# A change to a kernel

A Trainium2 kernel in raw Bass. Each change is traced through the code before it is run; then its result is given, and at the end why.

## The inputs

From the reference program:

~~~python
kernel_name = 'mk_adj_resnorm_d2_adj_r2_7dd7e8'
~~~

The reference program's inputs, by name, type and shape:

~~~text
x: float32 [64, 128, 128]
adj: float32 [64, 128, 128]
nodemask: float32 [64, 128]
L0_gnn_W1: float32 [5, 128, 256]
L0_gnn_b1: float32 [5, 256]
L0_gnn_W2: float32 [5, 256, 128]
L0_gnn_b2: float32 [5, 128]
L0_gnn_fusion_w: float32 [5]
L1_gnn_weight: float32 [5, 128, 128]
L1_gnn_w_ih: float32 [384, 128]
L1_gnn_w_hh: float32 [384, 128]
L1_gnn_b_ih: float32 [384]
L1_gnn_b_hh: float32 [384]
~~~

## The kernel

This version passes the check below. Parts that the changes do not touch are left out, as marked.

~~~python
import concourse.bass as bass
from concourse import mybir
from contextlib import ExitStack
B, N, D = 64, 128, 128
GROUPS = [list(range(25)), [0, 1, 2, 3, 4, 5, 6, 7, 8], [0, 9, 10, 11, 12, 13, 14],
          [6, 7, 8, 12, 13, 14], [3, 4, 5, 9, 10, 11]]
NG = len(GROUPS)
FN = 25
NP = 32
PACK = 128 // NP
HID = 256
HC = HID // 128
LAYERS = 5
GATES = 3 * D
EPS = 1e-5
CB = 16
CHUNKS = B // CB
SB = 4
SLOTS = CB // SB
COLS = SB * N
WINDOWS = LAYERS * SLOTS * CHUNKS
PER = LAYERS * SLOTS
TILES = [(0, 4, b) for b in range(0, CB, 4)] + [(1, 8, 0), (1, 8, 8)] + [(g, 16, 0) for g in (2, 3, 4)]
NT = len(TILES)
ROWS = [len(GROUPS[g]) * k for g, k, _ in TILES]
TA = [t for t in range(NT) if TILES[t][0] == 0]
TB = [t for t in range(NT) if TILES[t][0] != 0]
OFF = {}
for half in (TA, TB):
    at = 0
# ... lines 31 to 34 left out
def runs(nodes):
    out = []
    for i, v in enumerate(nodes):
        if out and v == out[-1][1] + out[-1][2]:
            out[-1][2] += 1
        else:
            out.append([i, v, 1])
    return [tuple(r) for r in out]
def visit_of(k):
    return (k // PER) * SLOTS + k % SLOTS
def layer_of(k):
    return (k % PER) // SLOTS
class Window:
    def __init__(self, k):
        self.k, self.sg, self.i, self.l, self.slot = k, k // PER, k % PER, layer_of(k), k % SLOTS
        self.prev, self.old = (k - 1) % SLOTS, (k - 2) % SLOTS
        self.turn = None if k < 1 else "step" if layer_of(k - 1) < LAYERS - 1 else "leave"
        self.out = None if k < 2 else "step" if layer_of(k - 2) < LAYERS - 1 else "leave"
        coming = visit_of(k + 2) if k + 2 < WINDOWS else B // SB
        self.enter = coming if layer_of(k + 2) == 0 and coming < B // SB else None
        self.feed = self.out == "step" or self.enter is not None
# ... lines 56 to 62 stand in the diff
    APPLY1 = {12: [(0, 0)], 13: [(0, 1)], 15: [(1, 0)], 16: [(1, 1), (2, 0)], 17: [(2, 1), (3, 0)], 18: [(3, 1)]}
    STATS2 = {3: 0, 4: 1, 6: 2, 7: 3}
    APPLY2 = {4: [(0, 0)], 5: [(0, 1)], 6: [(1, 0)], 7: [(1, 1)], 9: [(2, 0), (2, 1)], 10: [(3, 0)], 11: [(3, 1)]}
# ... lines 66 to 74 stand in the diff
    c = next_chunk(w)
    return None if c is None or w.i not in Plan.STATS1 else c * SLOTS + Plan.STATS1[w.i]
def apply1(w):
    c = w.sg if w.i < 2 else w.sg + 1
    return [] if c == 0 or c >= CHUNKS else [(c * SLOTS + j, HALVES[h]) for j, h in Plan.APPLY1.get(w.i, [])]
def stats2(w):
    return None if w.sg == 0 or w.i not in Plan.STATS2 else (w.sg - 1) * SLOTS + Plan.STATS2[w.i]
def apply2(w):
    return [] if w.sg == 0 else [((w.sg - 1) * SLOTS + j, HALVES[h]) for j, h in Plan.APPLY2.get(w.i, [])]
ALL_WINDOWS = [Window(k) for k in range(WINDOWS)]
def build(nc, x, adj, nodemask, W1, b1, W2, b2, fusion_w, weight, w_ih, w_hh, b_ih, b_hh, out):
    f32, f32r = mybir.dt.float32, mybir.dt.float32r
    ALU, ACT, AX = mybir.AluOpType, mybir.ActivationFunctionType, mybir.AxisListType
    ctx = ExitStack()
    with ctx:
        ctx.enter_context(nc.allow_non_contiguous_dma(reason="small rows of the adjacency"))
        def sb(name, shape, dt=f32):
            return ctx.enter_context(nc.sbuf_tensor(name, shape, dt))
# ... lines 93 to 105 stand in the diff
        ng = sb("ng", [128, 2, COLS])
        dg = sb("dg", [128, 2, COLS])
        wh = sb("wh", [128, 2, GATES], f32r)
        wf = sb("wf", [128, LAYERS, 2, GATES], f32r)
        ident = sb("ident", [128, 128])
        w1 = sb("w1", [128, NG, HID])
        w2 = sb("w2", [128, NG, HC, D])
        rows = sb("rows", [NG * HC + NG + 6, 128])
        biasc = sb("biasc", [128, NG * HC + NG + 6])
        maskr = sb("maskr", [B, N])
        maskc = sb("maskc", [128, B])
        gb = sb("gb", [128, 2])
        fw = sb("fw", [128, NG])
        fmx = sb("fmx", [128, 1])
        spare = sb("spare", [128, 1])
        euler = sb("euler", [128, NG])
        fsum = sb("fsum", [128, 1])
        fb2 = sb("fb2", [128, NG])
        ac = sb("ac", [128, CHUNKS, NT, FN])
# ... lines 125 to 132 left out
        minus_half = sb("minus_half", [128, NT])
        xt = sb("xt", [128, NT, D])
        s2 = sb("s2", [128, NT, D])
# ... lines 136 to 143 left out
        fused = sb("fused", [128, CB * NP])
# ... lines 145 to 147 left out
        wl = zg[:].rearrange("p o (l d) -> p (o l) d", d=D)[:, 0:LAYERS, :]
        wlt = cg[:].rearrange("p o (l d) -> p (o l) d", d=D)[:, 0:LAYERS, :]
        wit = ng[:, 0, 0:GATES]
        st1, ag1 = sb("st1", [128, SLOTS, SB, 6]), sb("ag1", [128, SLOTS, SB, 2])
# ... lines 152 to 159 stand in the diff
        BACK0 = (P[4], P[1], P[7], P[2])
        SHARED = dict(adj=(PL, PM), y=(PL, PM), ha=(PL, PM), hb=(PL, PM), s=(PL, PM, PL), o=(PM, PL), f=PM)
        def banks(c):
# ... lines 163 to 165 left out
        BI = NG * HC + NG
        bin_, bhn = biasc[:, BI + 2:BI + 3], biasc[:, BI + 5:BI + 6]
        wir_in, whr_in, fw_in, w_in, mask_in, wl_in, w1_in, w2_in, xt_in, xta_in, xt_pool_in, xa_in = map(sem, (
            "wir_in", "whr_in", "fw_in", "w_in", "mask_in", "wl_in", "w1_in", "w2_in", "xt_in", "xta_in", "xt_pool_in", "xa_in"))
        x0_in, a0_in = [sem(f"x0_in{h}") for h in range(2)], [sem(f"a0_in{h}") for h in range(2)]
        ac_in = [sem(f"ac{c}_in") for c in range(CHUNKS)]
        ac_act_in = sem("ac_act_in")
        ac_pool_in = [sem(f"ac{c}_pool_in") for c in range(2)]
        wit_ok, wlt_ok, table_ok, sub_ok, f0_ps, x0_ok, a0_ok = map(sem, (
            "wit_ok", "wlt_ok", "table_ok", "sub_ok", "f0_ps", "x0_ok", "a0_ok"))
        ident_ok, ac_zero, dve_c, pool_c, exp_ok = map(sem, ("ident_ok", "ac_zero", "dve_c", "pool_c", "exp_ok"))
        prep_t, prep_a, prep_f, prep_hi, prep_lo, fw_ok, b_ok = map(sem, (
            "prep_t", "prep_a", "prep_f", "prep_hi", "prep_lo", "fw_ok", "b_ok"))
        prep_c, deg_ok, pow_ok, am_ok, bda_ok, bdb_ok = map(sem, ("prep_c", "deg_ok", "pow_ok", "am_ok", "bda_ok", "bdb_ok"))
        t_ps, y_ps, h_ps, s_ps, o_ps, f_ps = map(sem, ("t_ps", "y_ps", "h_ps", "s_ps", "o_ps", "f_ps"))
        na_ok, nb_ok, ya_ok, yb_ok, ha_ok, hb0_ok, hb1_ok, sa_ok, sb_ok, oa_ok, ob_ok, x_ok, a_ok = map(sem, (
            "na_ok", "nb_ok", "ya_ok", "yb_ok", "ha_ok", "hb0_ok", "hb1_ok", "sa_ok", "sb_ok", "oa_ok", "ob_ok", "x_ok", "a_ok"))
        r_ps, i_ps, z_ps, T_ps, X_ps, F_ps, G_ps = map(sem, ("r_ps", "i_ps", "z_ps", "T_ps", "X_ps", "F_ps", "G_ps"))
        r_ok, z_ok, n_ok, t1_ok, c_ok, d_ok, e_ok, h_ok = map(sem, ("r_ok", "z_ok", "n_ok", "t1_ok", "c_ok", "d_ok", "e_ok", "h_ok"))
# ... lines 185 to 190 stand in the diff
        def tile_rows(dram, c, t):
            g, k, b0 = TILES[t]
            for i, v, n in runs(GROUPS[g]):
                yield i * k, n * k, dram[c * CB + b0:c * CB + b0 + k, v:v + n, :].rearrange("k n d -> n k d")
        def load_adj_rows(eng, c, tiles, done):
            for t in tiles:
                for r0, n, src in tile_rows(adj, c, t):
                    eng.dma_start(ac[r0:r0 + n, c, t, :], src[:, :, 0:FN]).then_inc(done, 16)
        def load_x_rows(eng, c, tiles, done):
# ... lines 200 to 211 stand in the diff
        def n_runs(tiles):
            return sum(len(runs(GROUPS[TILES[t][0]])) for t in tiles)
        SP_ADJ, ACT_ADJ, POOL_ADJ = TB[0:2] + TB[3:4] + TA[0:1], TB[2:3] + TA[1:2], TB[4:5] + TA[2:4]
        SP_ADJ1, POOL_ADJ1 = TA, TB
        XT_SP, XT_POOL = TB[0:3], TB[3:5]
        def gather_parts():
# ... lines 218 to 223 left out
            yield 2, 0, (rows_[:, :, 9:15], cols(2)[:, CB:].rearrange("p (n k) -> p k n", k=CB))
            yield 2, 1, (rows_[:, :, 0:1], cols(2)[:, 0:CB].rearrange("p (n k) -> p k n", k=CB))
# ... lines 226 to 231 left out
        def _(sp):
            sp.wait_ge(ac_zero, 1)
            load_adj_rows(sp, 0, SP_ADJ, ac_in[0])
            load_x_rows(sp, 0, TA, xta_in)
            load_x_rows(sp, 0, XT_SP, xt_in)
            sp.dma_start(w2[:], W2.rearrange("g (c h) d -> h g c d", c=HC)).then_inc(w2_in, 16)
            sp.wait_ge(ac_zero, 2)
# ... lines 239 to 253 stand in the diff
                sp.dma_start(out[b:b + SB, :, :].rearrange("b n d -> n b d"), xn[:, b:b + SB, :]).then_inc(out_ok, 16)
            for c in range(2, CHUNKS):
                sp.wait_ge(y_ps, 2 * c)
                load_x_rows(sp, c, range(NT), xt_in)
# ... lines 258 to 263 stand in the diff
        def counter(eng, signal):
            n = [0]
            def link(ins):
                n[0] += 1
                ins.then_inc(signal, 1)
                eng.wait_ge(signal, n[0])
            return link
        @block.gpsimd
        def _(pool):
            link = counter(pool, pool_c)
            nc.gpsimd.memset(ac[:, 0], 0.0).then_inc(ac_zero, 1)
            link(nc.gpsimd.memset(ident[:], 0.0))
# ... lines 276 to 281 stand in the diff
            load_x_rows(pool, 0, XT_POOL, xt_pool_in)
            def power(c):
                pool.wait_ge(deg_ok, c + 1)
                for some in (slice(0, len(TA)), slice(len(TA), NT)) if c == 0 else (slice(0, NT),):
                    nc.gpsimd.tensor_tensor(dinv[:, c, some], safe[:, some], minus_half[:, some], ALU.pow).then_inc(pow_ok, 1)
            def spread(c):
                pool.wait_ge(am_ok, c + 1)
                if c:
                    pool.wait_ge(t_ps, 2 * c)
                    a_t = am[0:ROWS[0], 0:4, :]
                    d = bda[0:ROWS[0], :].rearrange("p (a m k) -> p a m k", a=4, k=4)
                    nc.gpsimd.tensor_tensor(d, a_t.unsqueeze(3).to_broadcast([ROWS[0], 4, FN, 4]),
                                            ksel[4][0:ROWS[0], :].unsqueeze(1).unsqueeze(1).to_broadcast([ROWS[0], 4, FN, 4]),
                                            ALU.mult).then_inc(bda_ok, 1)
                for t0, nt, pieces in ((4, 2, [(0, 0, 1, 9)]), (6, 1, [(0, 0, 1, 1), (1, 9, 1, 6)]),
                                       (7, 1, [(0, 6, 2, 3)]), (8, 1, [(0, 3, 2, 3)])):
                    k, r, o = TILES[t0][1], ROWS[t0], OFF[t0]
                    a_t = am[0:r, t0:t0 + nt, :]
                    for i, v, s, n in pieces:
                        src = a_t[:, :, v:v + n] if s == 1 else a_t[:, 0, v:v + 12].rearrange("p (s m) -> p s m", s=2)[:, :, 0:n]
                        a = nt * s
                        d = bdb[0:r, o + i * k:o + i * k + a * n * k].rearrange("p (a m k) -> p a m k", a=a, k=k)
                        last = nc.gpsimd.tensor_tensor(
                            d, src.unsqueeze(3).to_broadcast([r, a, n, k]),
                            ksel[k][0:r, :].unsqueeze(1).unsqueeze(1).to_broadcast([r, a, n, k]), ALU.mult)
                    last.then_inc(bdb_ok, 1)
            def ones(visit):
# ... lines 309 to 317 stand in the diff
                    pool.wait_ge(ob_ok, (NG - 1) * c + g)
# ... lines 319 to 324 stand in the diff
                for q in HALVES[1]:
                    xq = xn[:, visit * SB + q, :]
                    last = nc.gpsimd.tensor_scalar(xq, xq, rs1[:, o, q:q + 1], nm1[:, o, q:q + 1], ALU.mult, ALU.add)
                last.then_inc(ln1_pool, 1)
            def deviation(ag, rs, nm, done, visit):
                nc.gpsimd.tensor_scalar(rs, ag[:, :, 1], EPS, 1.0, ALU.add, ALU.mult).then_inc(done, 1)
                nc.gpsimd.tensor_scalar(nm, ag[:, :, 0], -1.0, 0.0, ALU.mult, ALU.add).then_inc(done, 1)
                pool.wait_ge(done, 3 * visit + 1)
                nc.gpsimd.tensor_tensor(rs, rs, minus_half[:, 0:SB], ALU.pow).then_inc(done, 1)
                pool.wait_ge(done, 3 * visit + 3)
# ... lines 335 to 347 left out
            load_adj_rows(pool, 1, POOL_ADJ1, ac_pool_in[1])
# ... lines 349 to 357 left out
            norm1(2)
            power(1)
            for w in ALL_WINDOWS:
# ... lines 361 to 366 stand in the diff
                    deviation1(3)
                    norm1(3)
                if w.k == 1:
                    spread(1)
                if stats1(w) is not None:
                    deviation1(stats1(w))
                if stats2(w) is not None:
                    deviation2(stats2(w))
                if c is not None and w.i in Plan.ONES:
                    ones(c * SLOTS + Plan.ONES[w.i])
                if w.sg + 2 < CHUNKS and w.i == Plan.POWER:
                    power(w.sg + 2)
                if w.sg + 2 < CHUNKS and w.i == Plan.SPREAD:
                    spread(w.sg + 2)
            for visit in range((CHUNKS - 1) * SLOTS, B // SB):
                deviation2(visit)
        @block.scalar
        def _(act):
# ... lines 385 to 389 left out
            def load_rows(r0, src):
                act.dma_start(rows[r0:r0 + src.shape[0], :], src).then_inc(w_in, 16)
            def high_weights(l):
                act.wait_ge(prep_f, l + 1)
                nc.scalar.copy(wf[:, l, 0, :], P[WF_BANKS[l]][:, 0:GATES]).then_inc(prep_hi, 1)
            def adjacency(c):
                act.wait_ge(t_ps, 2 * c + 1)
                bank = banks(c)["adj"][0]
                for t in TA:
                    r, o = ROWS[t], OFF[t]
                    nc.scalar.activation(na[0:r, o:o + r], bank[0:r, o:o + r], ACT.Identity,
                                         scale=dinv[0:r, c, t:t + 1]).then_inc(na_ok, 1)
            def neighbours(c):
                act.wait_ge(y_ps, 2 * c + 1)
                nc.scalar.copy(ya[:], banks(c)["y"][0][:, 0:COLS_A]).then_inc(ya_ok, 1)
# ... lines 405 to 414 left out
            def second_a(c):
                act.wait_ge(s_ps, 3 * c + 1)
                nc.scalar.copy(s2[0:ROWS[0], 0:4, :],
                               banks(c)["s"][0][0:ROWS[0], :].rearrange("p (t d) -> p t d", t=4)).then_inc(sa_ok, 1)
# ... lines 419 to 423 left out
            def output_b(c):
                act.wait_ge(o_ps, 2 * c + 2)
                for g in range(1, NG):
                    a, b = group_cols(g)
                    nc.scalar.activation(part[:, a:b], banks(c)["o"][1][:, a:b], ACT.Relu, bias=fb2[:, g:g + 1],
                                         scale=fw[:, g:g + 1]).then_inc(ob_ok, 1)
            def norm1(visit, some=EVERY):
# ... lines 431 to 436 left out
                if SB - 1 in some or visit < SLOTS:
                    last.then_inc(ln1_ok, 1)
# ... lines 439 to 450 left out
            nc.scalar.copy(wit, P[0][:, 0:GATES]).then_inc(wit_ok, 1)
            act.wait_ge(prep_t, 2)
            nc.scalar.copy(wlt[:, 0:4, :], P[2][:].rearrange("p (l d) -> p l d", l=4))
            nc.scalar.copy(wlt[:, 4, :], P[3][:, GATES:512]).then_inc(wlt_ok, 1)
# ... lines 455 to 457 left out
            load_rows(NG * HC, b2)
            high_weights(1)
            load_rows(NG * HC + NG, b_ih.rearrange("(c h) -> c h", h=128))
            load_rows(NG * HC + NG + 3, b_hh.rearrange("(c h) -> c h", h=128))
            high_weights(2)
            high_weights(3)
            adjacency(0)
            neighbours(0)
            act.wait_ge(prep_t, 4)
            nc.scalar.copy(biasc[:], P[3][:, 128:128 + NG * HC + NG + 6]).then_inc(prep_a, 1)
            act.wait_ge(prep_t, 3)
            nc.scalar.copy(wh[:, 0, :], P[1][:, 0:GATES]).then_inc(prep_hi, 1)
# ... lines 470 to 473 left out
            act.wait_ge(b_ok, 1)
            output_a(0)
            output_b(0)
# ... lines 477 to 493 stand in the diff
            aggregated(0, PG)
            state(0, PL)
            high_state(1, PM)
            for w in ALL_WINDOWS:
# ... lines 498 to 506 stand in the diff
                    if w.i == Plan.HB:
                        hidden_b1(c)
                    if w.i == Plan.SA:
                        second_a(c)
                    if w.i == Plan.OA:
                        output_a(c)
                    if w.i == Plan.OB:
# ... lines 514 to 522 stand in the diff
                nc.scalar.activation(rg[:, p, :], PR[:], ACT.Sigmoid, bias=gb[:, 0:1]).then_inc(r_ok, 1)
                for visit, some in apply1(w):
# ... lines 525 to 533 stand in the diff
                if k in (1, 2):
                    state(k + 1, PL)
                act.wait_ge(z_ps, k + 1)
                nc.scalar.activation(zg[:, p, :], PZ[:], ACT.Sigmoid, bias=gb[:, 1:2]).then_inc(z_ok, 1)
                if k == 0:
                    aggregated(1, PT)
                act.wait_ge(c_ok, k + 1)
                nc.scalar.activation(ng[:, p, :], cg[:, p, :], ACT.Tanh, bias=bin_).then_inc(n_ok, 1)
                if k == 1:
                    aggregated(2, PG)
                    norm1(3, HALVES[0])
                if k == 2:
                    aggregated(3, PT)
                if w.feed and k >= 2:
                    aggregated(k + 2, PG)
                if w.turn == "step":
                    act.wait_ge(h_ok, k)
                    nc.scalar.copy(hhi[:, w.prev, :], hT[:, w.prev, :]).then_inc(hi_ok, 1)
# ... lines 552 to 554 left out
        def _(dve):
            link = counter(dve, dve_c)
            TT, TS, STT = nc.vector.tensor_tensor, nc.vector.tensor_scalar, nc.vector.scalar_tensor_tensor
# ... lines 558 to 560 left out
            dve.wait_ge(ident_ok, 1)
# ... lines 562 to 569 left out
            def degrees(c):
# ... lines 571 to 573 left out
                if c == 0:
                    dve.wait_ge(ac_in[c], 16 * n_runs(SP_ADJ))
                    dve.wait_ge(ac_act_in, 16 * n_runs(ACT_ADJ))
                    dve.wait_ge(ac_pool_in[c], 16 * n_runs(POOL_ADJ))
                elif c == 1:
                    dve.wait_ge(ac_in[c], 16 * n_runs(SP_ADJ1))
                    dve.wait_ge(ac_pool_in[c], 16 * n_runs(POOL_ADJ1))
                else:
                    dve.wait_ge(ac_in[c], 16 * n_runs(range(NT)))
# ... lines 583 to 586 left out
                TT(flat, flat, unit[:].rearrange("p t m -> p (t m)"), ALU.add).then_inc(prep_c, 1)
# ... lines 588 to 590 left out
                STT(safe[:], deg[:], 0.0, deg[:], ALU.is_equal, ALU.add).then_inc(deg_ok, 1)
                TS(zero[:], deg[:], 0.0, None, ALU.not_equal).then_inc(prep_c, 1)
            def scaled(c):
                dve.wait_ge(pow_ok, c + 2)
                dve.wait_ge(prep_c, 5 * c - (c > 0) + 4)
                TT(dinv[:, c, :], dinv[:, c, :], zero[:], ALU.mult).then_inc(prep_c, 1)
                dve.wait_ge(prep_c, 5 * c - (c > 0) + 5)
                TT(am[:], am[:], dinv[:, c, :].unsqueeze(2).to_broadcast(am[:].shape), ALU.mult).then_inc(am_ok, 1)
            def scaled_part(tiles):
                part_ = slice(tiles[0], tiles[-1] + 1)
                dve.wait_ge(pow_ok, 1 if tiles is TA else 2)
# ... lines 602 to 611 left out
            def adjacency(c):
                dve.wait_ge(t_ps, 2 * c + 2)
                for t in TB:
                    r, o = ROWS[t], OFF[t]
                    TS(nb[0:r, o:o + r], banks(c)["adj"][1][0:r, o:o + r], dinv[0:r, c, t:t + 1], None,
                       ALU.mult).then_inc(nb_ok, 1)
# ... lines 618 to 626 left out
            def second_b1(c):
                dve.wait_ge(s_ps, 3 * c + 2)
                nc.vector.tensor_copy(s2[0:ROWS[4], 4:6, :], banks(c)["s"][1][0:ROWS[4], 0:256].rearrange("p (t d) -> p t d", t=2)).then_inc(sb_ok, 1)
            def second_b2(c):
                dve.wait_ge(s_ps, 3 * c + 3)
                bank = banks(c)["s"][2]
                nc.vector.tensor_copy(s2[0:ROWS[6], 6, :], bank[0:ROWS[6], 0:128])
                nc.vector.tensor_copy(s2[0:ROWS[7], 7:9, :], bank[0:ROWS[7], 128:384].rearrange("p (t d) -> p t d", t=2)).then_inc(sb_ok, 1)
            def gather(c):
                dve.wait_ge(oa_ok, c + 1)
                for g, done, (into, these) in gather_parts():
                    dve.wait_ge(ob_ok, (NG - 1) * c + g)
                    if done:
                        dve.wait_ge(gathered, ADDS * c + done)
                    TT(into, into, these, ALU.add).then_inc(gathered, 1)
            def add_visit(visit):
                dve.wait_ge(x0_in[visit // 2], 16)
                dve.wait_ge(f0_ps, visit + 1)
                xv = xn[0:FN, visit * SB:(visit + 1) * SB, :].rearrange("p b d -> p (b d)")
                TT(xv, xv, BACK0[visit][0:FN, :], ALU.add).then_inc(x0_ok, 1)
# ... lines 647 to 655 stand in the diff
                for q in some:
                    rows_q = banks(c)["f"][q * NP:q * NP + FN, :].rearrange("p (t d) -> p t d", d=D)
                    TT(xc[:, lo:hi, q, :], xc[:, lo:hi, q, :], rows_q[:, lo:hi, :], ALU.add).then_inc(x_ok, 1)
            def norm1(visit):
# ... lines 660 to 662 left out
                else:
                    dve.wait_ge(x_ok, 2 * PACK * (visit // SLOTS - 1) + (PACK if visit % SLOTS == 0 else 2 * PACK))
                for q in EVERY:
                    last = nc.vector.bn_stats(st1[:, o, q, :], xn[:, visit * SB + q, :])
# ... lines 667 to 671 left out
            def low_weights(l):
                dve.wait_ge(prep_hi, l + 1 if l < 4 else l + 2)
                TT(wf[:, l, 1, :], P[WF_BANKS[l]][:, 0:GATES], wf[:, l, 0, :], ALU.subtract).then_inc(prep_lo, 1)
            def half_norm1(visit, some):
                o = visit % SLOTS
                dve.wait_ge(ln1_rs, visit + 1)
                for q in some:
                    xq = xn[:, visit * SB + q, :]
                    last = TS(xq, xq, rs1[:, o, q:q + 1], nm1[:, o, q:q + 1], ALU.mult, ALU.add)
                last.then_inc(ln1_dve, 1)
            def lo_state(m, source=None):
                dve.wait_ge(hi_ok, made(m))
                TT(hlo[:, m % SLOTS, :], hT[:, m % SLOTS, :] if source is None else source[:], hhi[:, m % SLOTS, :],
# ... lines 685 to 691 stand in the diff
                TT(dg[:, p, :], zg[:, p, :], dg[:, p, :], ALU.mult).then_inc(e_ok, 1)
                dve.wait_ge(e_ok, k)
                TT(hT[:, s, :], ng[:, p, :], dg[:, p, :], ALU.add).then_inc(h_ok, 1)
            def leave(visit, bank):
                dve.wait_ge(F_ps, visit + 1)
                for q in EVERY:
                    b = visit * SB + q
                    last = STT(xn[:, b, :], bank[:, q * D:(q + 1) * D], maskc[:, b:b + 1], xn[:, b, :], ALU.mult, ALU.add)
                last.then_inc(sum_ok, 1)
            def norm2(visit):
                o = visit % SLOTS
                dve.wait_ge(sum_ok, visit + 1)
                for q in EVERY:
                    last = nc.vector.bn_stats(st2[:, o, q, :], xn[:, visit * SB + q, :])
# ... lines 706 to 722 left out
            TT(wh[:, 1, :], P[1][:, 0:GATES], wh[:, 0, :], ALU.subtract).then_inc(prep_lo, 1)
            dve.wait_ge(fw_in, 16)
            link(nc.vector.tensor_reduce(fmx[:], fw[:], AX.X, ALU.max, negate=True))
            TS(fw[:], fw[:], fmx[:], None, ALU.add).then_inc(sub_ok, 1)
# ... lines 727 to 736 left out
            TT(fb2[:], biasc[:, NG * HC:BI], fw[:], ALU.mult).then_inc(b_ok, 1)
# ... lines 738 to 747 left out
            lo_state(0, PL)
            dve.wait_ge(prep_a, 2)
            low_weights(4)
            lo_neighbours(0, PG)
            norm1(2)
            ones(1)
            lo_state(1, PM)
            degrees(1)
            for w in ALL_WINDOWS:
# ... lines 757 to 765 stand in the diff
                    if w.i == Plan.SA:
                        second_b1(c)
                    if w.i == Plan.SB:
                        second_b2(c)
                    if w.i == Plan.BACK:
                        add(c, True)
                    if w.i in Plan.REST:
                        add(c, False, range(2) if w.i == Plan.REST[0] else range(2, PACK))
                if w.out == "leave":
                    leave(w.left, PT)
                if stats1(w) is not None:
                    norm1(stats1(w))
                if stats2(w) is not None:
                    norm2(stats2(w))
                if w.sg + 2 < CHUNKS and w.i == Plan.DEGREES:
                    degrees(w.sg + 2)
                if k and ALL_WINDOWS[k - 1].turn == "step":
# ... lines 783 to 788 stand in the diff
                dve.wait_ge(t1_ok, k + 1)
                TT(cg[:, p, :], cg[:, p, :], PI[:], ALU.add).then_inc(c_ok, 1)
                if w.turn:
                    end_step(k, w.prev)
                if k == 0:
                    lo_neighbours(1, PT)
                    norm1(3)
                if k == 1:
                    lo_neighbours(2, PG)
# ... lines 798 to 807 stand in the diff
            norm2(final - 3)
            leave(final - 1, PT)
            norm2(final - 2)
            end_step(WINDOWS, SLOTS - 1)
            norm2(final - 1)
            leave(final, PL)
            norm2(final)
        @block.tensor
        def _(pe):
            MM, TR = nc.tensor.matmul, nc.tensor.transpose
            pe.wait_ge(ident_ok, 1)
            def fused_weights(l):
                MM(P[WF_BANKS[l]][:, 0:GATES], wlt[:, l, :], wit, start=True, stop=True).then_inc(prep_f, 1)
            def turn_adjacency(c, t):
                half, bd, bank = (0, bda, banks(c)["adj"][0]) if t in TA else (1, bdb, banks(c)["adj"][1])
                r, o = ROWS[t], OFF[t]
                return TR(bank[0:r, o:o + r], bd[0:r, o:o + r], ident[0:r, 0:r])
            def adjacency(c):
                pe.wait_ge(bda_ok, len(TA) + c)
                for t in TA:
                    last = turn_adjacency(c, t)
                last.then_inc(t_ps, 1)
                pe.wait_ge(bdb_ok, 4 * c + 4)
                for t in TB:
                    last = turn_adjacency(c, t)
                last.then_inc(t_ps, 1)
# ... lines 834 to 852 left out
            def neighbours(c):
                pe.wait_ge(xta_in, 16 * n_runs(TA))
                if c:
                    pe.wait_ge(xt_in, 16 * (n_runs(XT_SP) + n_runs(range(NT)) * c))
                for half, nn, bank, ready in ((TA, na, banks(c)["y"][0], na_ok), (TB, nb, banks(c)["y"][1], nb_ok)):
# ... lines 858 to 861 left out
                    if c:
                        pe.wait_ge(ready, len(half) * (c + 1))
# ... lines 864 to 869 left out
            def hidden_a(c):
# ... lines 871 to 873 left out
                for h in range(HC):
                    MM(banks(c)["ha"][h][:, 0:COLS_A], w1[:, 0, h * 128:(h + 1) * 128], ya[:], start=True, stop=True).then_inc(h_ps, 1)
# ... lines 876 to 939 left out
            TR(P[3][:, GATES:512], wl[:, 4, :], ident[:]).then_inc(prep_t, 1)
# ... lines 941 to 953 left out
            TR(P[3][:, 128:128 + nr], rows[:], ident[0:nr, 0:nr]).then_inc(prep_t, 1)
# ... lines 955 to 966 left out
            TR(P[3][:, GATES:GATES + B], maskr[:], ident[0:B, 0:B])
            fused_weights(4)
            stay_warm(8, P[4])
# ... lines 970 to 973 left out
            for _ in range(12):
                MM(PR[:, 0:128], wh[:, 0, 0:128], wh[:, 0, 128:256], start=True, stop=True)
            def turn(bank, src):
                for q in range(SB):
                    last = TR(bank[:, q * 128:(q + 1) * 128], src(q), ident[:])
                return last
# ... lines 980 to 986 stand in the diff
                MM(bank[:], w[:, 0, cols], xhi, start=start, stop=False)
                MM(bank[:], w[:, 0, cols], xlo, start=False, stop=False)
                return MM(bank[:], w[:, 1, cols], xhi, start=False, stop=stop)
            def entering(visit):
                return lambda q: xn[:, visit * SB + q, :]
            def enter(visit, bank):
                pe.wait_ge(ln1_ok, visit + 1)
                if visit in (1, 2, 3):
                    pe.wait_ge(ln1_pool, visit)
                if visit == 0:
                    pe.wait_ge(ln1_dve, 1)
                turn(bank, entering(visit)).then_inc(X_ps, 1)
            enter(0, PL)
            pe.wait_ge(a0_ok, 1)
            aggregate(0, PG, entering(0))
            for w in ALL_WINDOWS:
                k, s = w.k, w.slot
                xhi, xlo = hhi[:, s, :], hlo[:, s, :]
                pe.wait_ge(hi_ok, made(k))
                if k == 0:
                    pe.wait_ge(x0_ok, SLOTS)
                    gates = ((PR, 0), (PH, 2), (PZ, 1))
                    for bank, g in gates:
                        MM(bank[:], wh[:, 0, g * D:(g + 1) * D], xhi, start=True, stop=False)
                        MM(bank[:], wh[:, 1, g * D:(g + 1) * D], xhi, start=False, stop=False)
                    pe.wait_ge(lo_ok, 1)
                    for bank, g in gates:
                        MM(bank[:], wh[:, 0, g * D:(g + 1) * D], xlo, start=False, stop=bank is PH)
                else:
                    pe.wait_ge(lo_ok, made(k))
                    pe.wait_ge(r_ok, k)
                    product(PR, wh, 0, xhi, xlo, True, False)
                    pe.wait_ge(t1_ok, k)
                    product(PH, wh, 2, xhi, xlo, True, True)
                    pe.wait_ge(z_ok, k)
# ... lines 1022 to 1032 stand in the diff
                        hidden_a(c)
                    if w.i == Plan.HB:
                        hidden_b(c)
                    if w.i == Plan.SA:
                        second_a(c)
                        second_b1(c)
                    if w.i == Plan.SB:
                        second_b2(c)
                    if w.i == Plan.OA:
                        output_a(c)
                    if w.i == Plan.OB:
                        output_b(c)
                    if w.i == Plan.BACK:
                        back(c)
                if k == 0:
                    enter(1, PM)
                if k in (1, 2):
                    pe.wait_ge(hT_ok, 2 * k - 1)
                    enter(k + 1, PL)
                if k == 3:
                    pe.wait_ge(glo_ok, 4)
                if w.out:
                    pe.wait_ge(h_ok, k - 1)
# ... lines 1056 to 1069 stand in the diff
                    pe.wait_ge(c_ok, k)
                product(PI, wl_now, 2, xhi, xlo, True, True).then_inc(i_ps, 1)
                product(PZ, wl_now, 1, xhi, xlo, False, True).then_inc(z_ps, 1)
                if k == 0:
                    pe.wait_ge(a0_ok, 2)
                    pe.wait_ge(prep_lo, 6)
                    aggregate(1, PT, entering(1))
                if k == 1:
                    pe.wait_ge(glo_ok, 1)
                    pe.wait_ge(a_ok, 1)
                    aggregate(2, PG, entering(2))
                if k == 2:
                    pe.wait_ge(nat_ok, 1)
                    pe.wait_ge(a_ok, 2)
                    aggregate(3, PT, entering(3))
                if w.feed and k >= 2:
# ... lines 1086 to 1098 stand in the diff
                    pe.wait_ge(sum_ok, visit_of(k - 1) + 1)
                turn(bank, lambda q: hT[:, k % SLOTS, q * 128:(q + 1) * 128]).then_inc(F_ps, 1)
_INS = ["x", "adj", "nodemask", "L0_gnn_W1", "L0_gnn_b1", "L0_gnn_W2", "L0_gnn_b2", "L0_gnn_fusion_w",
        "L1_gnn_weight", "L1_gnn_w_ih", "L1_gnn_w_hh", "L1_gnn_b_ih", "L1_gnn_b_hh"]
def kernel(**inputs):
# ... lines 1104 to 1109 left out
    for name in _INS:
        a = _np.ascontiguousarray(inputs[name])
        arrays[f"in_{name}_dram"] = a
        args.append(nc.dram_tensor(f"in_{name}_dram", a.shape, _mybir.dt.from_np(a.dtype), kind="ExternalInput").ap())
    args.append(nc.dram_tensor("out_0_dram", (B, N, D), _mybir.dt.float32, kind="ExternalOutput").ap())
# ... lines 1115 to 1117 left out
~~~

## The check

Each version is built for the chip and then run in the instruction-level simulator with its race detector on. The run must end, and the outputs must be finite and agree with the reference within bounds. A version can fail by a data race, a semaphore race, a deadlock, NaN or inf, wrong values, a read of memory that it has not written, or a refusal by the build. The simulator fills memory that was never written with NaN and refuses most reads of bytes that still belong to an earlier tile.

## Change 1, to the kernel above

~~~diff
--- before.py
+++ after.py
@@ -56,7 +56,7 @@
         self.left = visit_of(k - 2) if self.out == "leave" else None
         self.turned = None if self.out != "step" else (k - 2) // PER * (PER - SLOTS) + (k - 2) % PER
 class Plan:
-    ADJ, Y, HA, HB, SA, SB, OA, OB, GATHER, BACK, REST = 2, 3, 4, 5, 6, 7, 7, 8, 9, 10, (12, 13)
+    Y, HA, HB, SA, SB, OA, OB, GATHER, BACK, REST = 3, 4, 5, 6, 7, 7, 8, 9, 10, (12, 13)
     DEGREES, POWER, SCALED, SPREAD = 8, 10, 11, 12
     ONES = {2: 0, 5: 1, 11: 2, 13: 3}
     STATS1 = {11: 0, 14: 1, 15: 2, 16: 3}
@@ -66,9 +66,11 @@
 HALVES = (range(SB // 2), range(SB // 2, SB))
 EVERY = range(SB)
 def made(k):
-    return SLOTS + 1 if k == SLOTS - 1 else SLOTS if k == SLOTS else k + 1
-def adjacency_in(c):
-    return Plan.Y if c == 1 else Plan.ADJ
+    return k + 2 if k % PER == SLOTS - 1 else k if k % PER == SLOTS else k + 1
+def first_window(visit):
+    return visit // SLOTS * PER + visit % SLOTS
+def coming_in(k):
+    return ALL_WINDOWS[k].enter if 2 <= k < WINDOWS else None
 def next_chunk(w):
     return w.sg + 1 if w.sg + 1 < CHUNKS else None
 def stats1(w):
@@ -93,13 +95,15 @@
         def sem(name):
             return ctx.enter_context(nc.semaphore(name))
         xn = sb("xn", [128, B, D])
-        an = sb("an", [128, B, N])
+        an = sb("an", [128, B + 1, N], f32r)
+        raw = sb("raw", [128, CB, N])
         hT = sb("hT", [128, SLOTS, COLS])
         hhi = sb("hhi", [128, SLOTS, COLS], f32r)
         hlo = sb("hlo", [128, SLOTS, COLS], f32r)
-        nat = sb("nat", [128, SLOTS, SB, D])
-        ghi = sb("ghi", [128, SLOTS, COLS], f32r)
-        glo = sb("glo", [128, SLOTS, COLS], f32r)
+        nat = sb("nat", [128, SB, D])
+        er = sb("er", [128, 2, 2, SB, D], f32r)
+        ghi = sb("ghi", [128, 2, COLS], f32r)
+        glo = sb("glo", [128, 2, COLS], f32r)
         rg = sb("rg", [128, 2, COLS])
         zg = sb("zg", [128, 2, COLS])
         cg = sb("cg", [128, 2, COLS])
@@ -152,8 +156,15 @@
         rs1, nm1 = sb("rs1", [128, SLOTS, SB]), sb("nm1", [128, SLOTS, SB])
         st2, ag2 = sb("st2", [128, SLOTS, SB, 6]), sb("ag2", [128, SLOTS, SB, 2])
         rs2, nm2 = sb("rs2", [128, SLOTS, SB]), sb("nm2", [128, SLOTS, SB])
-        P = [ctx.enter_context(nc.psum_tensor(f"p{i}", [128, 512], f32)) for i in range(8)]
+        P = [ctx.enter_context(nc.psum_tensor(f"p{i}", [128, 512], f32)) for i in range(5)]
+        PGL = ctx.enter_context(nc.psum_tensor("pgl", [128, 2 * 512], f32))
+        P += [PGL[:, 0:512], PGL[:, 512:1024]]
+        P.append(ctx.enter_context(nc.psum_tensor("p7", [128, 512], f32)))
         PR, PH, PZ, PI, PT, PG, PL, PM = P
+        both = PGL[:].rearrange("p (q o n) -> p q o n", q=SB, o=2)
+        SUMS, STATE = both[:, :, 0, :], both[:, :, 1, :]
+        def by_graph(ap):
+            return ap.rearrange("p (q n) -> p q n", q=SB)
         WF_BANKS = (3, 4, 6, 7, 3)
         ALONE = dict(adj=(P[0], P[2]), y=(P[5], P[4]), ha=(P[0], P[2]), hb=(P[5], P[3]), s=(P[4], P[1], P[0]),
                      o=(P[2], P[5]))
@@ -185,6 +196,7 @@
         hi_ok, lo_ok, nat_ok, ghi_ok, glo_ok = map(sem, ("hi_ok", "lo_ok", "nat_ok", "ghi_ok", "glo_ok"))
         bn1, ln1_st, ln1_rs, ln1_ok, sum_ok, bn2, ln2_st, ln2_rs, ln2_ok, out_ok = map(sem, (
             "bn1", "ln1_st", "ln1_rs", "ln1_ok", "sum_ok", "bn2", "ln2_st", "ln2_rs", "ln2_ok", "out_ok"))
+        ehi_ok, elo_ok, raw_in = sem("ehi_ok"), sem("elo_ok"), sem("raw_in")
         gathered, dev1, dev2, ln1_dve, ln1_pool, hT_ok = map(sem, (
             "gathered", "dev1", "dev2", "ln1_dve", "ln1_pool", "hT_ok"))
         block = ctx.enter_context(nc.Block())
@@ -200,12 +212,15 @@
             for t in tiles:
                 for r0, n, src in tile_rows(x, c, t):
                     eng.dma_start(xt[r0:r0 + n, t, :], src).then_inc(done, 16)
-        def load_half(eng, dst, src, b, done):
-            eng.dma_start(dst[:, b:b + CB // 2, :], src[b:b + CB // 2, :, :].rearrange("b n d -> n b d")).then_inc(done, 16)
+        def load_half(eng, dst, src, b, done, at=None):
+            at = b if at is None else at
+            eng.dma_start(dst[:, at:at + CB // 2, :], src[b:b + CB // 2, :, :].rearrange("b n d -> n b d")).then_inc(done, 16)
         def load_chunk(eng, c):
-            for dst, src in ((xn, x), (an, adj)):
-                for b in (c * CB, c * CB + CB // 2):
-                    load_half(eng, dst, src, b, xa_in)
+            for b in (c * CB, c * CB + CB // 2):
+                load_half(eng, xn, x, b, xa_in)
+        def load_graphs(eng, c):
+            for at in (0, CB // 2):
+                load_half(eng, raw, adj, c * CB + at, raw_in, at)
         def group_cols(g):
             mine = [t for t in TB if TILES[t][0] == g]
             return OFF[mine[0]], OFF[mine[-1]] + ROWS[mine[-1]]
@@ -239,15 +254,17 @@
             load_adj_rows(sp, 1, SP_ADJ1, ac_in[1])
             for h in range(2):
                 load_half(sp, xn, x, h * CB // 2, x0_in[h])
-                load_half(sp, an, adj, h * CB // 2, a0_in[h])
+                load_half(sp, raw, adj, h * CB // 2, a0_in[h])
             sp.wait_ge(y_ps, 2)
             load_x_rows(sp, 1, range(NT), xt_in)
-            for c in range(1, CHUNKS):
-                if c >= 2:
-                    sp.wait_ge(xa_in, 64 * (c - 1))
+            load_chunk(sp, 1)
+            sp.wait_ge(a0_ok, 2)
+            sp.wait_ge(a_ok, 2)
+            load_graphs(sp, 1)
+            for c in range(2, CHUNKS):
+                sp.wait_ge(xa_in, 32 * (c - 1))
                 load_chunk(sp, c)
-                if c >= 2:
-                    load_adj_rows(sp, c, range(NT), ac_in[c])
+                load_adj_rows(sp, c, range(NT), ac_in[c])
             def leave(visit):
                 sp.wait_ge(ln2_ok, visit + 1)
                 b = visit * SB
@@ -258,6 +275,8 @@
                 if c == 3:
                     for slot in range(SLOTS):
                         leave(slot)
+                sp.wait_ge(a_ok, SLOTS * c - 2)
+                load_graphs(sp, c)
             for visit in range(SLOTS, B // SB):
                 leave(visit)
             sp.wait_ge(out_ok, 16 * (B // SB))
@@ -276,6 +295,8 @@
             nc.gpsimd.affine_select(out=ident[:], in_=ident[:], compare_op=ALU.not_equal, fill=1.0, base=0,
                                     pattern=[[-1, 128]], channel_multiplier=1).then_inc(ident_ok, 1)
             load_adj_rows(pool, 0, POOL_ADJ, ac_pool_in[0])
+            pool.wait_ge(ident_ok, 1)
+            nc.gpsimd.tensor_copy(an[:, B, :], ident[:])
             nc.gpsimd.memset(euler[:], 2.718281828459045)
             link(nc.gpsimd.memset(minus_half[:], -0.5))
             pool.dma_start(fw[:], fusion_w.partition_broadcast(128)).then_inc(fw_in, 16)
@@ -309,9 +330,9 @@
                 if visit < SLOTS:
                     pool.wait_ge(a0_in[visit // 2], 16)
                 else:
-                    pool.wait_ge(xa_in, 64 * (visit // SLOTS))
+                    pool.wait_ge(raw_in, 32 * (visit // SLOTS))
                 ab = an[:, visit * SB:(visit + 1) * SB, :]
-                nc.gpsimd.tensor_scalar(ab, ab, 0.0, 0.0, ALU.is_equal, ALU.is_equal).then_inc(a_ok, 1)
+                nc.gpsimd.tensor_scalar(ab, raw[:, visit % SLOTS * SB:(visit % SLOTS + 1) * SB, :], 0.0, 0.0, ALU.is_equal, ALU.is_equal).then_inc(a_ok, 1)
             def gather(c):
                 pool.wait_ge(oa_ok, c + 1)
                 for g, done, (into, these) in gather_parts():
@@ -319,6 +340,12 @@
                     if done:
                         pool.wait_ge(gathered, ADDS * c + done)
                     nc.gpsimd.tensor_tensor(into, into, these, ALU.add).then_inc(gathered, 1)
+            def low_rows(k):
+                visit = ALL_WINDOWS[k].enter
+                pool.wait_ge(ehi_ok, visit - SLOTS + 1)
+                pool.wait_ge(G_ps, k + 1)
+                nc.gpsimd.tensor_tensor(er[:, visit % 2, 1], xn[:, visit * SB:(visit + 1) * SB, :], er[:, visit % 2, 0],
+                                        ALU.subtract).then_inc(elo_ok, 1)
             def norm1(visit):
                 o = visit % SLOTS
                 pool.wait_ge(ln1_rs, visit + 1)
@@ -361,6 +388,8 @@
                 c = next_chunk(w)
                 if c is not None and w.i == Plan.GATHER:
                     gather(c)
+                if coming_in(w.k) is not None:
+                    low_rows(w.k)
                 pool.wait_ge(n_ok, w.k + 1)
                 nc.gpsimd.tensor_tensor(dg[:, w.k % 2, :], hT[:, w.slot, :], ng[:, w.k % 2, :], ALU.subtract).then_inc(d_ok, 1)
                 if w.k == 0:
@@ -477,17 +506,24 @@
             high_weights(4)
             nc.scalar.copy(maskc[:], P[3][:, GATES:GATES + B]).then_inc(prep_a, 1)
             def high_state(visit, bank):
-                act.wait_ge(X_ps, visit + 1)
-                nc.scalar.copy(hhi[:, visit % SLOTS, :], bank[:]).then_inc(hi_ok, 1)
+                if visit < SLOTS:
+                    act.wait_ge(X_ps, visit + 1)
+                    nc.scalar.copy(hhi[:, visit % SLOTS, :], bank[:]).then_inc(hi_ok, 1)
+                else:
+                    act.wait_ge(G_ps, first_window(visit) + 1)
+                    nc.scalar.copy(by_graph(hhi[:, visit % SLOTS, :]), STATE).then_inc(hi_ok, 1)
             def state(visit, bank):
                 if visit < SLOTS:
                     act.wait_ge(lo_ok, made(visit))
+                    nc.scalar.copy(hT[:, visit % SLOTS, :], bank[:]).then_inc(hT_ok, 1)
                 else:
-                    act.wait_ge(X_ps, visit + 1)
-                nc.scalar.copy(hT[:, visit % SLOTS, :], bank[:]).then_inc(hT_ok, 1)
+                    nc.scalar.copy(by_graph(hT[:, visit % SLOTS, :]), STATE).then_inc(hT_ok, 1)
             def aggregated(m, bank):
                 act.wait_ge(G_ps, m + 1)
-                nc.scalar.copy(ghi[:, m % SLOTS, :], bank[:]).then_inc(ghi_ok, 1)
+                if coming_in(m - 2) is None:
+                    nc.scalar.copy(ghi[:, m % 2, :], bank[:]).then_inc(ghi_ok, 1)
+                else:
+                    nc.scalar.copy(by_graph(ghi[:, m % 2, :]), SUMS).then_inc(ghi_ok, 1)
             norm1(0, HALVES[0])
             high_state(0, PL)
             norm1(1, HALVES[0])
@@ -498,9 +534,8 @@
                 k, s, p = w.k, w.slot, w.k % 2
                 c = next_chunk(w)
                 if c is not None:
-                    if w.i == adjacency_in(c):
+                    if w.i == Plan.Y:
                         adjacency(c)
-                    if w.i == Plan.Y:
                         neighbours(c)
                     if w.i == Plan.HA:
                         hidden_a(c)
@@ -514,9 +549,11 @@
                         output_b(c)
                 if k == 2:
                     high_state(3, PL)
+                if coming_in(k - 1) is not None:
+                    high_state(coming_in(k - 1), None)
                 if w.out == "step":
                     act.wait_ge(T_ps, w.turned + 1)
-                    nc.scalar.copy(nat[:, w.old], PT[:].rearrange("p (b d) -> p b d", b=SB)).then_inc(nat_ok, 1)
+                    nc.scalar.copy(nat[:], PT[:].rearrange("p (b d) -> p b d", b=SB)).then_inc(nat_ok, 1)
                 if k == 1:
                     high_state(2, PL)
                 act.wait_ge(r_ps, k + 1)
@@ -525,9 +562,8 @@
                     norm1(visit, some)
                 for visit, some in apply2(w):
                     norm2(visit, some)
-                if w.enter is not None and k >= 2:
-                    state(w.enter, PL)
-                    high_state(w.enter, PL)
+                if coming_in(k - 1) is not None:
+                    state(coming_in(k - 1), None)
                 if k == 0:
                     state(1, PM)
                     norm1(2, HALVES[0])
@@ -647,9 +683,9 @@
             def ones(visit):
                 dve.wait_ge(a0_in[visit // 2], 16)
                 ab = an[:, visit * SB:(visit + 1) * SB, :]
-                TS(ab, ab, 0.0, 0.0, ALU.is_equal, ALU.is_equal).then_inc(a0_ok, 1)
+                TS(ab, raw[:, visit * SB:(visit + 1) * SB, :], 0.0, 0.0, ALU.is_equal, ALU.is_equal).then_inc(a0_ok, 1)
             def add(c, first, some=range(PACK)):
-                dve.wait_ge(xa_in, 64 * c)
+                dve.wait_ge(xa_in, 32 * c)
                 dve.wait_ge(f_ps, c)
                 lo, hi = (0, 1) if first else (1, CB // PACK)
                 xc = xn[0:FN, c * CB:(c + 1) * CB, :].rearrange("p (t k) d -> p t k d", k=PACK)
@@ -685,7 +721,18 @@
                    ALU.subtract).then_inc(lo_ok, 1)
             def lo_neighbours(m, bank):
                 dve.wait_ge(ghi_ok, m + 1)
-                TT(glo[:, m % SLOTS, :], bank[:], ghi[:, m % SLOTS, :], ALU.subtract).then_inc(glo_ok, 1)
+                if coming_in(m - 2) is None:
+                    TT(glo[:, m % 2, :], bank[:], ghi[:, m % 2, :], ALU.subtract).then_inc(glo_ok, 1)
+                else:
+                    TT(by_graph(glo[:, m % 2, :]), SUMS, by_graph(ghi[:, m % 2, :]), ALU.subtract).then_inc(glo_ok, 1)
+            def lo_entering(m):
+                dve.wait_ge(hi_ok, made(m))
+                TT(by_graph(hlo[:, m % SLOTS, :]), STATE, by_graph(hhi[:, m % SLOTS, :]), ALU.subtract).then_inc(lo_ok, 1)
+            def high_rows(k):
+                visit = ALL_WINDOWS[k].enter
+                dve.wait_ge(ln1_ok, visit + 1)
+                dve.wait_ge(G_ps, k + 1)
+                nc.vector.tensor_copy(er[:, visit % 2, 0], xn[:, visit * SB:(visit + 1) * SB, :]).then_inc(ehi_ok, 1)
             def end_step(k, s):
                 p = (k - 1) % 2
                 dve.wait_ge(d_ok, k)
@@ -757,9 +804,8 @@
                 k, s, p = w.k, w.slot, w.k % 2
                 c = next_chunk(w)
                 if c is not None:
-                    if w.i == adjacency_in(c):
+                    if w.i == Plan.Y:
                         adjacency(c)
-                    if w.i == Plan.Y:
                         neighbours(c)
                     if w.i == Plan.HB:
                         hidden_b0(c)
@@ -783,6 +829,8 @@
                     lo_state(k + 2)
                 if k in (1, 2):
                     lo_state(k + 1, PL)
+                if coming_in(k - 1) is not None:
+                    lo_entering(k + 1)
                 dve.wait_ge(r_ok, k + 1)
                 STT(cg[:, p, :], PH[:], bhn, rg[:, p, :], ALU.add, ALU.mult).then_inc(t1_ok, 1)
                 dve.wait_ge(i_ps, k + 1)
@@ -798,10 +846,10 @@
                     scaled(1)
                 if k == 2:
                     lo_neighbours(3, PT)
-                if k >= 2 and w.enter is not None:
-                    lo_state(k + 2)
                 if k >= 2 and w.feed:
                     lo_neighbours(k + 2, PG)
+                if coming_in(k + 1) is not None:
+                    high_rows(k + 1)
                 if w.sg + 2 < CHUNKS and w.i == Plan.SCALED:
                     scaled(w.sg + 2)
             final = B // SB - 1
@@ -980,7 +1028,15 @@
             def aggregate(m, bank, src):
                 b = visit_of(m) * SB
                 for q in range(SB):
-                    last = MM(bank[:, q * N:(q + 1) * N], src(q), an[:, b + q, :], start=True, stop=True)
+                    last = MM(bank[:, q * N:(q + 1) * N], src(q), an[:, b + q, :].bitcast(f32), start=True, stop=True)
+                last.then_inc(G_ps, 1)
+            def enter_and_aggregate(k):
+                visit = ALL_WINDOWS[k].enter
+                for q in range(SB):
+                    b = visit * SB + q
+                    moving = an[:, b:B + 1:B - b, :]
+                    MM(both[:, q], er[:, visit % 2, 0, q, :], moving, start=True, stop=False)
+                    last = MM(both[:, q], er[:, visit % 2, 1, q, :], moving, start=False, stop=True)
                 last.then_inc(G_ps, 1)
             def product(bank, w, g, xhi, xlo, start, stop):
                 cols = slice(g * D, (g + 1) * D)
@@ -1022,11 +1078,6 @@
                     product(PZ, wh, 1, xhi, xlo, True, False)
                 c = next_chunk(w)
                 if c is not None:
-                    if w.i == Plan.ADJ and c > 1:
-                        pe.wait_ge(hi_ok, k + 2)
-                        pe.wait_ge(hT_ok, SLOTS * c)
-                        pe.wait_ge(x_ok, 2 * PACK * (c - 1))
-                        adjacency(c)
                     if w.i == Plan.Y:
                         neighbours(c)
                     if w.i == Plan.HA:
@@ -1056,14 +1107,9 @@
                     if k >= 3 and layer_of(k - 3) == LAYERS - 1:
                         pe.wait_ge(sum_ok, visit_of(k - 3) + 1)
                     turn(PT, lambda q: hT[:, w.old, q * 128:(q + 1) * 128]).then_inc(T_ps if w.out == "step" else F_ps, 1)
-                if w.enter is not None and k >= 2:
-                    pe.wait_ge(ob_ok, (NG - 1) * (w.enter // SLOTS + 1))
-                    pe.wait_ge(hi_ok, k + 2)
-                    pe.wait_ge(hT_ok, w.enter)
-                    enter(w.enter, PL)
                 pe.wait_ge(ghi_ok, k + 1)
                 pe.wait_ge(glo_ok, k + 1)
-                xhi, xlo = ghi[:, s, :], glo[:, s, :]
+                xhi, xlo = ghi[:, k % 2, :], glo[:, k % 2, :]
                 wl_now = wf[:, w.l]
                 product(PR, wl_now, 0, xhi, xlo, False, True).then_inc(r_ps, 1)
                 if k:
@@ -1086,13 +1132,21 @@
                     pe.wait_ge(glo_ok, 3 if k == 2 else k + 2)
                     if w.enter is not None:
                         pe.wait_ge(a_ok, w.enter - 1)
-                        aggregate(k + 2, PG, entering(w.enter))
+                        pe.wait_ge(elo_ok, w.enter - SLOTS + 1)
+                        pe.wait_ge(ob_ok, (NG - 1) * (w.enter // SLOTS + 1))
+                        pe.wait_ge(hT_ok, w.enter)
+                        if w.enter % SLOTS:
+                            pe.wait_ge(lo_ok, made(k + 1))
+                        enter_and_aggregate(k)
                     else:
                         pe.wait_ge(nat_ok, w.turned + 1)
-                        aggregate(k + 2, PG, lambda q: nat[:, w.old, q, :])
-                if k == adjacency_in(1) - 1:
-                    pe.wait_ge(hT_ok, SLOTS)
-                    adjacency(1)
+                        aggregate(k + 2, PG, lambda q: nat[:, q, :])
+                if c is not None and w.i == Plan.Y - 1:
+                    pe.wait_ge(hT_ok, SLOTS * c)
+                    pe.wait_ge(lo_ok, made(k + 1))
+                    if c > 1:
+                        pe.wait_ge(x_ok, 2 * PACK * (c - 1))
+                    adjacency(c)
             for k, bank in ((WINDOWS - 2, PT), (WINDOWS - 1, PL)):
                 pe.wait_ge(h_ok, k + 1)
                 if bank is PT:
~~~

### Trace

1. Hunks in order.
- `Plan` loses `ADJ`; adjacency copies move to `Plan.Y` = 3.
- `made`, `first_window` and `coming_in` are defined.
- SBUF: `an` is f32r with 65 graphs, `raw` holds 16, `nat` one visit, `er` is new, and `ghi`/`glo` have two slots.
- PSUM: banks 5 and 6 become `PGL`; `SUMS` and `STATE` are views over both.
- New semaphores `ehi_ok`, `elo_ok`, `raw_in`; SP loads x under `xa_in` (32 per chunk) and adjacency under `raw_in`.
- Pool: identity into `an[:, B, :]`, `ones` from `raw`, `low_rows`.
- ACT: `high_state`, `state`, `aggregated`, `nat`.
- DVE: `ones`, `add`, `lo_neighbours`, `lo_entering`, `high_rows`.
- PE: `enter_and_aggregate` replaces `enter`; adjacency sits at the end of window i=2; waits are changed.

2. Space. Growth is an +512, raw +8192, nat -6144, er +8192, ghi and glo -8192: net +2560 bytes per partition. Several tensors are on omitted lines, so the total cannot be formed.

3. Moving operand. `an[:, b:B + 1:B - b, :]` for b=16 names 16 and 64; for b=63 it names 63 and 64. Each is 2x128 columns in `both[:, q]`, 256 fp32. q=0,1 fill bank 5 and q=2,3 fill bank 6, so no matmul crosses a bank. The `start=True` of q=1 clears the bits of bank 5, but the pair of q=0 is already complete, and PE runs matmuls in program order. Stationary `er` and moving `an` are both f32r; the older aggregate uses `.bitcast(f32)` beside fp32 sources. The shapes and types agree.

4. Who writes the identity slot? Pool waits `ident_ok` 1, copies, and later issues the `ones` that raise `a_ok`. PE waits `a_ok` at w.enter-1 = 3 in window 18. Pool partitions stay core to core, and a core finishes this copy before its later share. This closes.

5. Does `made` match production? Around c=1, ACT makes state 20 in window 19, 21 in 20, 22 in 21 at the start and 24 at its end, then 23 in window 22. Increment counts are 21, 22, 23, 24, 25. `made(24)=24` and `made(23)=25`. DVE makes lo states in the same order: window 22 runs `lo_state(24)` and then `lo_entering(23)`. For c=0, `made(3)=5` and `made(4)=4`, as before. This closes.

6. Is `raw` reloaded too early? Chunk 0 is read by DVE `ones` (a0_ok 2) and Pool `ones` (a_ok 2); SP waits for both. Chunk 2 waits a_ok 6, raised by `ONES` in windows 2, 5, 11, 13; chunk 3 waits 10. Readers wait `raw_in` 32, 64, 96, and no further load is in flight at those values. x uses 32 per chunk on `xa_in`, with SP waiting 32*(c-1) before the next. SP's wait for 6 ends at window 13, and chunk 2 is first needed at window 22. No cycle appears.

7. `er`. For visit 4, k=18: DVE runs `high_rows(18)` at the end of window 17, waiting ln1_ok 5 (window 13) and G_ps 19. Pool waits ehi_ok 1 and raises elo_ok 1; PE waits elo_ok 1. Visit 6 at k=20 reuses slot 0, and G_ps 21 is the increment of the entry at window 18, the last reader. Visit 7's last half is normalised in window 18 and needed in window 20. This closes.

8. Two slots of `ghi`/`glo`. m=k+2 overwrites m=k. ACT waits G_ps k+3, and PE issues that aggregate in window k behind its three `ghi`/`glo` products. The single `nat` is read by the aggregate of window k and rewritten only after the T_ps of window k+1, later on PE. Both close.

9. Bank users between entries. At k=19, PE waits `hT_ok` 5 and, as 5 % 4 is nonzero, `lo_ok` made(20)=21, before overwriting both banks. So the `STATE` readers of visit 4 have finished; `glo_ok` 21 covers `SUMS`. Windows 20 and 21 are alike. At k=18 the PL users finished with `ob_ok` 8. These close.

10. What follows the last entry of a group? Visit 7 is written in window 21 as m=23. Its `STATE` is read by three instructions, all in window 22: ACT `high_state(7)`, ACT `state(7)`, DVE `lo_entering(23)`. Half of `STATE` (q=0,1: columns 128-255 and 384-511) lies in PG, bank 5. In window 22 `w.out` is "step" and `w.enter` is None, so PE takes the else branch: `aggregate(k + 2, PG, lambda q: nat[:, q, :])`, rewriting all 512 columns of PG. Does some wait place the three reads first?

11. PE waits up to that aggregate at k=22: hi_ok 23, lo_ok 23, r_ok 22, t1_ok 22, z_ok 22, h_ok 21, a sum_ok for window 19, ghi_ok 23, glo_ok 23, c_ok 22, glo_ok 24, nat_ok 17.
- nat_ok 17 (`turned` = 16) is ACT's copy in window 22. `high_state(7)` precedes it on ACT, so that read is covered.
- `state(7)` comes later on ACT, after `rg` sigmoid 23. Its increment is hT_ok 8, which is not waited for here.
- `lo_entering(23)` gives lo_ok 25; PE has waited only for 23. glo_ok 24 was raised by DVE in window 21, before that read.
- c_ok 22 and h_ok 21 stem from windows up to 22's beginning at most and do not follow `lo_entering(23)`.
Neither read is ordered before the PE write.

12. Can the waits after it help? The adjacency block waits `hT_ok` SLOTS*c = 8 and `lo_ok` made(23)=25, exactly the missing values, but it comes after the PG aggregate and guards PL and PM. For sg=3 next_chunk is None and even that is absent. At k=2 the question does not arise, because visit 3 entered through PL alone. So the first occurrence is k=22, repeated at 42 and 62.

13. Is the overlap real in time? Once r_ps 23 fires, ACT must run a 512-column sigmoid and then a 512-column copy out of two banks, while PE has six products left. Nothing forces ACT to win. The Trainium skill's PSUM page says that a TensorE write and a ScalarE or VectorE read of one bank and quadrant must be semaphore-guarded by bank, and the hardware does not arbitrate.

14. Remaining place: adjacency for c>1 now runs at the end of window 2 and its copies in window 3. glo_ok 24 covers `SUMS` in PL, x_ok covers PM, and t_ps covers the copies. This closes.

15. Weighing: semaphore counts, slots and loads close, and no cycle was found. The unordered accesses are PE's PG aggregate at window 22 against `state(7)` and `lo_entering(23)` reading `STATE` in bank 5. The missing order exists on every schedule; wrong values would only follow if PE won. Space is the residual unknown. The forecast is a data race on bank 5.

Verdict before the run: it fails with a data race (chance of passing: 9 in 100).

### Result

The version failed with a data race.

~~~text
PsumBankConflict: PSUM bank conflict (core 0): DVE READ(pgl) and the earlier Activation READ(pgl) both use PSUM bank 5, partitions 0-31, and nothing orders them: the earlier instruction is Activation instruction #200 and engine DVE is only synchronized with Activation instructions through #199.
Prior Instruction I-1121 : ACT TensorCopy wait:S[G_ps]>=21 out=[dt.float32r@hhi_set:[[2048, 128], [1, 512]]] in=[dt.float32@pgl_set+128:[[1024, 128], [256, 4], [1, 128]]]  update:S[hi_ok]++1
Current Instruction I-2541 : DVE TensorTensor wait:S[ghi_ok]>=21 out=[dt.float32r@glo_set:[[1024, 128], [1, 512]]] in=[dt.float32@pgl_set:[[1024, 128], [256, 4], [1, 128]], dt.float32r@ghi_set:[[1024, 128], [1, 512]]] op=AluOpType.subtract  update:S[glo_ok]++1
~~~

## Trying a fix

G_ps 21 belongs to the ACT read: `high_state(4)`, whose `first_window` is 20, reads `STATE` in window 19. ghi_ok 21 belongs to the DVE read: `lo_neighbours(20)` reads `SUMS` at the end of window 18. The change interleaved both views across banks 5 and 6. ACT raises ghi_ok 21 and continues to `high_state(4)`, while DVE starts its subtraction; neither waits for the other. ACT must wait glo_ok 21. The same slip follows: hi_ok releases `lo_entering(20)` while ACT's `state(4)` reads `STATE`, so `state` needs lo_ok `made(20)`. The last entry also needs the order found missing in steps 10 to 12: window 22's aggregate needs hT_ok 8 and lo_ok 25. Waits at the later accesses keep the shared PSUM layout.

~~~diff
--- before.py
+++ after.py
@@ -512,4 +512,5 @@
                 else:
                     act.wait_ge(G_ps, first_window(visit) + 1)
+                    act.wait_ge(glo_ok, first_window(visit) + 1)
                     nc.scalar.copy(by_graph(hhi[:, visit % SLOTS, :]), STATE).then_inc(hi_ok, 1)
             def state(visit, bank):
@@ -518,4 +519,5 @@
                     nc.scalar.copy(hT[:, visit % SLOTS, :], bank[:]).then_inc(hT_ok, 1)
                 else:
+                    act.wait_ge(lo_ok, made(first_window(visit)))
                     nc.scalar.copy(by_graph(hT[:, visit % SLOTS, :]), STATE).then_inc(hT_ok, 1)
             def aggregated(m, bank):
@@ -1141,4 +1143,7 @@
                     else:
                         pe.wait_ge(nat_ok, w.turned + 1)
+                        if coming_in(k - 1) is not None:
+                            pe.wait_ge(hT_ok, coming_in(k - 1) + 1)
+                            pe.wait_ge(lo_ok, made(k + 1))
                         aggregate(k + 2, PG, lambda q: nat[:, q, :])
                 if c is not None and w.i == Plan.Y - 1:
~~~

The four reads of each entry now run in one chain: `aggregated`, `lo_neighbours`, `high_state`, `lo_entering`, `state`; PE then waits for its end before rewriting bank 5. The new ACT waits name DVE work that needs only earlier ACT increments, and PE has issued the r products before `state`, so no cycle appears. No space is added. The remaining risk is another unordered access that this early stop hid, perhaps on a left-out line. Chance of passing: 83 in 100.

The patched version passed the check.

The run confirms the ordered schedule as a whole in the simulator; no hunk was run alone, and the patched version was not run on a chip. It is a cure: the shared layout stays, and the accesses to each shared bank are put in order. The `glo_ok` wait could also stand in `aggregated`, after its `SUMS` copy. "The four reads" are five. "needs only earlier ACT increments" omits PE's `F_ps`, awaited by `leave` before `lo_entering(20)`.

## Why change 1 failed

The Trainium skill's PSUM page gives the deciding rule: two engines must not access one bank and quadrant at once, reads against reads included. It reports a collision error and wrong data on trn2, so the results on a chip would be at risk whenever the reads overlap. Before the change the aggregate was read from PG and the state from PL, separate banks, so the `ghi_ok` wait was enough.

The trace in hindsight. The outcome was reached by a cause other than the one reported. Step 11 decided it, with PE's write against two reads in window 22; the message names ACT against DVE. Step 15 is false in listing "The unordered accesses are PE's PG aggregate at window 22" as the set: reads of one entry by ACT and DVE are unordered too. Step 9 tested readers only against PE's next write, never against each other; its "These close" holds for that write and not for the reads among themselves. The race of step 11 holds by the printed waits, though no run reported it; the patched version orders it with `hT_ok` and `lo_ok` waits in the else branch. Step 15's "wrong values would only follow if PE won" is too narrow for a chip, where a read that collides with a write can return wrong data. Step 13 guessed at timing, and its "six products left" is a miscount: after `r_ps` two `product` calls remain before the aggregate, which are six matmuls. Step 2's space doubt is settled: the build got through.

To carry over. When values that were in separate PSUM banks are interleaved over shared banks, list every ACT and DVE access to each bank and find waits, direct or through a chain, that order each pair on different engines in one bank and quadrant, reads against reads included, as well as against TensorE's next write.
